# A change to a kernel

A Trainium2 kernel in Tile. Each change is traced through the code before it is run; then its result is given, and at the end why.

## The inputs

From the reference program:

~~~python
kernel_name = 'mk_gnn_resnorm_d2_gnn_r8_443f5c'
~~~

The reference program's inputs, by name, type and shape:

~~~text
x: float32 [12500, 128]
src: int32 [200000]
dst: int32 [200000]
edge_attr_16: float32 [200000, 16]
edge_type_9: int32 [200000]
L0_gnn_W_msg: float32 [128, 128]
L0_gnn_b_msg: float32 [128]
L0_gnn_edge_embed: float32 [9, 128]
L0_gnn_W_ih: float32 [384, 128]
L0_gnn_W_hh: float32 [384, 128]
L0_gnn_b_ih: float32 [384]
L0_gnn_b_hh: float32 [384]
L1_gnn_enc_w0: float32 [16, 128]
L1_gnn_enc_b0: float32 [128]
L1_gnn_w1_0: float32 [128, 256]
L1_gnn_b1_0: float32 [256]
L1_gnn_g0: float32 [256]
L1_gnn_be0: float32 [256]
L1_gnn_rm0: float32 [256]
L1_gnn_rv0: float32 [256]
L1_gnn_w2_0: float32 [256, 128]
L1_gnn_b2_0: float32 [128]
L1_gnn_enc_w: float32 [2, 16, 128]
L1_gnn_enc_b: float32 [2, 128]
L1_gnn_w1: float32 [2, 256, 256]
L1_gnn_b1: float32 [2, 256]
L1_gnn_g: float32 [2, 256]
L1_gnn_be: float32 [2, 256]
L1_gnn_rm: float32 [2, 256]
L1_gnn_rv: float32 [2, 256]
L1_gnn_w2: float32 [2, 256, 128]
L1_gnn_b2: float32 [2, 128]
~~~

## The kernel

This version passes the check below. Parts that the changes do not touch are left out, as marked.

~~~python
from contextlib import ExitStack
from itertools import chain
import concourse.bass as bass
import concourse.tile as tile
from concourse import mybir
from concourse._compat import with_exitstack
F32 = mybir.dt.float32
BF16 = mybir.dt.bfloat16
I32 = mybir.dt.int32
U16 = mybir.dt.uint16
AF = mybir.ActivationFunctionType
OP = mybir.AluOpType
# ... lines 13 to 16 left out
NT = 9
DE = 16
EPS = 1e-5
P = 128
NB = -(-N // P)
NPAD = NB * P
NW = NB + 2
H3 = 3 * H
SL = 32
CW = NB * SL
NTL = -(-CW // P)
TC = NTL + 1
TG = 3
GROUPS = -(-NTL // TG)
# ... lines 31 to 36 left out
CELL = 5
PLANS = (Plan("C", IC, 5),)
RT = sum(p.rt for p in PLANS)
TW = CELL + NTL
assert PLANS[0].rt <= CELL and CELL % 2 == NTL % 2 == 1
# ... lines 42 to 56 left out
LR = 3584
EW = 1 + 3 * DE
EA = 1 + DE
E6 = 6 * EA
NTX = NT + 1
LCAP = 1567 * P
# ... lines 63 to 67 left out
assert EP * EC == E and all(p.ic % (4 * TG) == 0 for p in PLANS)
assert LCAP >= E and (LCAP + 8 * P) // P % LW == 0 and NW % ZE == NW % ZO == 0
assert LR * RW >= E + NB * NQ * (RW - 1) and LR % 2 == 0
@with_exitstack
def gnn_kernel(ctx: ExitStack, tc: tile.TileContext, x, xx, src, dst, ea, et, w_msg, w_ihT, w_hhT, b_msg,
               emb, b_ih, b_hh, encT, w1, w2, b2, bnp, out):
    nc = tc.nc
    PSUM = bass.MemoryType.PSUM
    def dram(name, shape, dtype=F32):
        return nc.dram_tensor(name, shape, dtype, kind="Internal").ap()
    srt = {k: dram(f"sorted{k}", (FRONT + SN,)) for k in "AB"}
    lists = {k: dram(f"list{k}", (LCAP + 8 * P, 1), I32) for k in "AC"}
    lists["B"] = dram("listB", ((LR + NQ * P) * RW, 1), I32)
    tables = [dram(f"table{i}", (P * NW, H3), BF16) for i in range(4)]
    ovf = [dram("ovf0", (P * NW, H + NTX))] + [dram(f"ovf{i}", (P * NW, H)) for i in (1, 2, 3)]
    ovfe = dram("ovfe", (P * NW, EA))
    x1d = dram("x1", (P, NB, H))
    def by_node(t, b0, n):
        return t.rearrange("(p b) f -> p b f", b=NW)[:, b0:b0 + n, :]
    inrow = [dram(f"inrow{i}", (NB, n), BF16) for i, n in enumerate((CW, CW))]
    outrow0 = dram("outrow0", (NB, CW), BF16)
    typerow = dram("typerow", (NB, CW), BF16)
    eaTd = dram("eaT", (E6, NPAD), BF16)
# ... lines 91 to 96 stand in the diff
    iota = ctile([P, P], "iota")
    G.iota(iota, pattern=[[1, P]], base=0, channel_multiplier=0, allow_small_or_imprecise_dtypes=True)
    pidx = ctile([P, 1], "pidx")
    G.iota(pidx, pattern=[[0, 1]], base=0, channel_multiplier=1, allow_small_or_imprecise_dtypes=True)
    diff = ctile([P, P], "ident")
    G.iota(diff, pattern=[[1, P]], base=0, channel_multiplier=-1, allow_small_or_imprecise_dtypes=True)
    before = ctile([P, P], "before")
    V.tensor_scalar(before, diff, 0.0, None, op0=OP.is_gt)
    after = ctile([P, P], "after")
    V.tensor_scalar(after, diff, 0.0, None, op0=OP.is_lt)
    ident = diff
    V.tensor_scalar(ident, diff, 0.0, None, op0=OP.is_equal)
    identb = ctile([P, P], "identb", BF16)
    V.tensor_copy(identb, ident)
# ... lines 111 to 113 left out
    V.tensor_scalar(iotab, iota, -200.0, None, op0=OP.add)
    w = {}
    def rsqrt(to, var, shape, pool):
        v = pool.tile(shape, F32, name="rs_v")
        r = pool.tile(shape, F32, name="rs_r")
        q = pool.tile(shape, F32, name="rs_q")
        V.tensor_scalar(v, var, EPS, None, op0=OP.add)
# ... lines 121 to 124 left out
        V.tensor_scalar(r, r, 0.5, None, op0=OP.mult)
        V.reciprocal(to, r)
    def load_weights():
        q = nc.scalar
        with tc.tile_pool(name="wtmp", bufs=1, side="right") as wp:
            def part(name, shape, ap):
                t = wp.tile(shape, F32, name=name)
# ... lines 132 to 149 left out
            for i, ke in enumerate((0, 2, 4)):
                we.append(part(f"we{i}", [P, 2 * H], w1[ke * P:(ke + 1) * P, :]))
# ... lines 152 to 154 left out
            A.copy(w["wa"], ps[:, 0:3 * H])
# ... lines 156 to 159 left out
            ew = wp.tile([NTX, 4 * H], F32, name="ew")
# ... lines 161 to 166 left out
            q.dma_start(ew[NT:NTX, :], bs)
# ... lines 168 to 191 left out
            six = wp.tile([NTX, 6, NTX], F32, name="six")
            V.tensor_copy(six, ident[:NTX, None, :NTX].to_broadcast([NTX, 6, NTX]))
            ps = pss.tile([P, 512], F32, name="split")
            T.matmul(ps[:6 * NTX, :], six.rearrange("p a b -> p (a b)"), ew, start=True, stop=True)
            yield
            stacked("ew", ps[:6 * NTX, :], masks(NTX), 6 * NTX, 4 * H)
            ec = wp.tile([H, 3, 6, EA], F32, name="ec")
            V.tensor_copy(ec, ec1[:, :, None, :].to_broadcast([H, 3, 6, EA]))
# ... lines 200 to 216 left out
    def layer_weights(i):
# ... lines 218 to 222 left out
        nc.scalar.dma_start(w["b2"], b2[i:i + 1, :].to_broadcast([P, H]))
    def blanks():
# ... lines 225 to 227 left out
        for k in "ABC":
            n = lists[k].shape[0] // P
            c = LW if n % LW == 0 else 512
            t = lists[k].rearrange("(p r c) o -> p r (c o)", p=P, c=c)
            q.dma_start(t, pads[:, None, :c].to_broadcast([P, n // c, c]))
# ... lines 233 to 242 left out
    def sorter(bufs, end):
# ... lines 244 to 253 left out
        def exchange(c, first, cd, halved=False):
            nonlocal cur
            n = SC // 2
            if halved and c < 10:
                for h in range(2):
                    hs = slice(h * n, (h + 1) * n)
                    exchanged(bufs[cur][:, hs], bufs[1 - cur][:, hs], c, first, cd)
            else:
                exchanged(bufs[cur], bufs[1 - cur], c, first, cd)
# ... lines 263 to 274 left out
        def turn():
            nonlocal cur
            a, b = bufs[cur], bufs[1 - cur]
            for q in range(2):
# ... lines 279 to 282 left out
                A.copy(b[:, q * 1024:(q + 1) * 1024], ps.rearrange("p a b -> p (a b)"))
# ... lines 284 to 301 left out
        return bufs[cur]
    cols = ctx.enter_context(tc.tile_pool(name="cols", bufs=1))
    XC = 7
    assert all(p.rt <= XC for p in PLANS)
    def xtiles(n):
        return [xpool.tile([P, XC, H3], BF16, name=f"x{k}") for k in range(n)]
    def piece(xt, b):
        return xt[b // XC][:, b % XC, :]
# ... lines 310 to 312 left out
    typecol = cols.tile([P, NB, TC], BF16, name="typecol")
# ... lines 314 to 324 left out
    V.tensor_scalar(sel, iota[:NB, :4 * NTL].rearrange("p (t r) -> p r t", r=4), pidx[:NB], None, op0=OP.is_equal)
    pre = ExitStack()
    pst = pre.enter_context(tc.tile_pool(name="pst", bufs=2, space=PSUM))
    pss = pre.enter_context(tc.tile_pool(name="pss", bufs=2, space=PSUM))
    kp = pre.enter_context(tc.tile_pool(name="keysA", bufs=1, side="right"))
# ... lines 330 to 332 left out
    kb = ExitStack()
    kbp = kb.enter_context(tc.tile_pool(name="keysB", bufs=1, side="right"))
    keys = {k: [p.tile([P, SC], F32, name=f"key{k}{i}") for i in range(2)] for k, p in (("A", kp), ("B", kbp))}
    sbb = kbp.tile([EP, EC], BF16, name="sbb")
    dbb = kbp.tile([EP, EC], BF16, name="dbb")
    hs = ExitStack()
    hp, hp2 = (hs.enter_context(tc.tile_pool(name=f"hist{n}", bufs=n, side="right")) for n in (1, 2))
    ints = ExitStack()
    ip = ints.enter_context(tc.tile_pool(name="ints", bufs=1, side="right"))
# ... lines 342 to 353 left out
    G.iota(eid, pattern=[[1, EC]], base=0, channel_multiplier=EC)
    for t in (*outcol, typecol, slcol):
# ... lines 356 to 359 left out
    def key_b():
        V.tensor_single_scalar(sb, srci, 7, op=OP.logical_shift_right)
        V.tensor_single_scalar(srci, srci, P - 1, op=OP.bitwise_and)
        V.tensor_scalar(neg, sb, float(-NEG), None, op0=OP.add)
        V.tensor_single_scalar(neg, neg, 31, op=OP.arith_shift_right)
        A.copy(sbb, sb)
        V.scalar_tensor_tensor(sb, neg, -62.0, sb, op0=OP.mult, op1=OP.add)
        V.tensor_scalar(sb, sb, -35.0, None, op0=OP.add)
        V.scalar_tensor_tensor(eid, srci, 18, eid, op0=OP.logical_shift_left, op1=OP.bitwise_or)
        V.scalar_tensor_tensor(eid, sb, 25, eid, op0=OP.logical_shift_left, op1=OP.bitwise_or)
        V.tensor_tensor(keys["B"][0][:EP, :EC].bitcast(I32), eid, neg, op=OP.bitwise_xor)
        signed("B")
    def key_a():
        V.tensor_single_scalar(eid, dsti, P - 1, op=OP.bitwise_and)
        V.tensor_single_scalar(dsti, dsti, 7, op=OP.logical_shift_right)
        A.copy(dbb, dsti)
        yield
        V.tensor_scalar(eti, eti, 0.0, float(NT - 1), op0=OP.max, op1=OP.min)
        V.scalar_tensor_tensor(eti, eid, 4, eti, op0=OP.logical_shift_left, op1=OP.bitwise_or)
        V.scalar_tensor_tensor(eti, dsti, 18, eti, op0=OP.logical_shift_left, op1=OP.bitwise_or)
        V.scalar_tensor_tensor(eti, srci, 11, eti, op0=OP.logical_shift_left, op1=OP.bitwise_or)
        V.scalar_tensor_tensor(eti, sb, 25, eti, op0=OP.logical_shift_left, op1=OP.bitwise_or)
        V.tensor_tensor(keys["A"][0][:EP, :EC].bitcast(I32), eti, neg, op=OP.bitwise_xor)
        signed("A")
        V.tensor_scalar(sgn, pidx, float(NEG), None, op0=OP.is_lt)
# ... lines 385 to 389 left out
    def pieces3(v, to, n, cols):
        ps = pss.tile([P, 512], F32, name="split")
        T.matmul(ps[:n, :cols], ident[:n, :n], v, start=True, stop=False, skip_group_check=True)
        for k in range(3):
            A.copy(to(k), ps[:n, :cols])
            if k < 2:
                T.matmul(ps[:n, :cols], nidentb[:n, :n], to(k), start=False, stop=(k == 1), skip_group_check=True)
    def first_table():
        with tc.tile_pool(name="xsplit", bufs=2, side="right") as sp:
# ... lines 399 to 404 left out
            for k in range(NB // XC):
                then = load(k + 1) if k + 1 < NB // XC else None
                for b0 in range(0, XC, 4):
                    bs = slice(b0, min(b0 + 4, XC))
                    pieces3(xf[:, bs, :], lambda i: X[k][:, bs, i * H:(i + 1) * H], P, (bs.stop - b0) * H)
                    if bs.stop == XC:
                        nc.sync.dma_start(by_node(tables[0], k * XC, XC), X[k])
# ... lines 412 to 415 left out
    cps = psa.tile([P, 512], F32, name="acc")
    class Sizes:
        def __init__(self):
            one, self.oap = hp, hp2
            self.iof = one.tile([EP, NB, HC], BF16, name="iof")
            V.tensor_copy(self.iof, iota[:EP, :NB, None].to_broadcast([EP, NB, HC]))
            self.bias = one.tile([EP, NB], F32, name="bias")
            V.tensor_scalar(self.bias, iota[:EP, :NB], 0.5, None, op0=OP.add)
# ... lines 424 to 429 left out
            for t in self.ot:
                for q in range(1, NQ):
                    G.tensor_copy(t[:, NB + q - 1, :], quarter[:, q:q + 1].to_broadcast([EP, HT]))
# ... lines 433 to 445 left out
        def vector(self):
# ... lines 447 to 450 left out
            V.tensor_tensor(oa, self.iof, sbb[:, None, k * HC:(k + 1) * HC].to_broadcast([EP, NB, HC]),
                            op=OP.is_equal)
            self.oa.append(oa)
# ... lines 454 to 464 left out
    def starts():
# ... lines 466 to 473 left out
        rps = psa.tile([P, 512], F32, name="acc")
# ... lines 475 to 487 left out
        V.tensor_scalar(start, incl, rst, None, op0=OP.add)
    def added(k, lst, width, sources, target, pool_name, ahead=0, side="right", part=None):
        def group(lp, at):
# ... lines 491 to 511 left out
            V.tensor_tensor(bitsv, key.bitcast(I32), neg, op=OP.bitwise_xor)
            top = small("top")
            V.tensor_scalar(top, bitsv, 25, 127, op0=OP.logical_shift_right, op1=OP.bitwise_and)
            V.scalar_tensor_tensor(top, neg, 62.0, top, op0=OP.mult, op1=OP.add)
            V.tensor_scalar(top, top, 35.0, None, op0=OP.add)
            def field(shift, mask):
                f = small(f"f{shift}")
                V.tensor_scalar(f, bitsv, shift, mask, op0=OP.logical_shift_right, op1=OP.bitwise_and)
                return f
            node, rows = sources(top, field, lp)
            nodef = small("nodef", F32)
            V.tensor_copy(nodef, node)
            diag = lp.tile([P, P], F32, name="diag")
            V.tensor_scalar(diag, ident, nodef, None, op0=OP.mult)
# ... lines 526 to 537 stand in the diff
            V.tensor_tensor(same, same, after, op=OP.mult)
            dup = small("dup", F32)
            V.tensor_reduce(dup, same, axis=AX.X, op=OP.add)
            V.tensor_scalar(dup, dup, 0.0, None, op0=OP.is_equal)
            rest = small("rest", F32)
            V.tensor_scalar(rest, pidx, float(NW), float(NB + 1), op0=OP.mult, op1=OP.add)
            V.tensor_sub(nodef, nodef, rest)
            to = small("to")
            V.scalar_tensor_tensor(to, nodef, dup, rest, op0=OP.mult, op1=OP.add)
            G.indirect_dma_start(out=target, in_=cur, in_offset=None,
                                 out_offset=bass.IndirectOffsetOnAxis(ap=to, axis=0))
            yield
        if part is not False:
            groups = nc.values_load(count[lst][:, 1:2], min_val=0, max_val=LR // 2 if lst == "B" else LCAP // P,
                                    skip_runtime_bounds_check_because="it counts groups of the edges")
            with tc.tile_pool(name=pool_name, bufs=1, side="right") as lp:
                with tc.For_i(0, groups, 1) as g:
                    for _ in group(lp, lists[lst][ahead * P:, :][bass.ds(g * P, P), :]):
                        pass
        if ahead and part is not True:
            yield
            with tc.tile_pool(name=pool_name + "a", bufs=1, side=side) as lp:
                for g in range(ahead):
                    yield from group(lp, lists[lst][g * P:(g + 1) * P, :])
    def spill(i, part=None):
        def sources(top, field, lp):
# ... lines 564 to 568 left out
            x3 = lp.tile([P, H3], BF16, name="x3")
            G.indirect_dma_start(out=x3, out_offset=None, in_=tables[i],
                                 in_offset=bass.IndirectOffsetOnAxis(ap=frm, axis=0))
            rows = lp.tile([P, H + NTX], F32, name="rows")
# ... lines 573 to 578 left out
            V.tensor_scalar(rows[:, H:], iota[:, :NTX], t, None, op0=OP.is_equal)
            return to, rows
        if i < 2:
            return added("A", "A", H if i else H + NTX, sources, ovf[i], f"spill{i}", 2, part=part)
# ... lines 583 to 613 left out
    def add_up(b, at):
        if b % XC == 0:
            owns.append(owp.tile([P, XC, EA], F32, name="own"))
            nc.sync.dma_start(owns[-1], by_node(ovfe, b, XC))
        own = owns[-1][:, b % XC, :]
        oh = eop.tile([P, P, WC], BF16, name="eoh")
        a3 = attr3[b % 2]
        for f0 in range(0, P, P // 2):
            if f0 == 0:
                A.copy(a3[:, :, 1:EA], at)
                V.tensor_sub(at, at, a3[:, :, 1:EA])
            else:
                A.copy(a3[:, :, EA:EA + DE], at)
                V.tensor_sub(a3[:, :, EA + DE:], at, a3[:, :, EA:EA + DE])
            V.tensor_tensor(oh[:, f0:f0 + P // 2, :], iotas[:, f0:f0 + P // 2, :WC],
# ... lines 629 to 635 stand in the diff
            yield
        V.tensor_add(own, own, ps[:, :EA])
        V.tensor_add(own[:, 1:], own[:, 1:], ps[:, EA:EA + DE])
        V.tensor_add(own[:, 1:], own[:, 1:], ps[:, EA + DE:EW])
        yield
        if early:
            yield
            yield
        if b % XC < XC - 1:
            return
        own = owns[-1]
        own6 = ow6.tile([P, XC, 6, EA], BF16, name="own6")
        times = lambda n: own[:, :, None, :].to_broadcast([P, XC, n, EA])
        V.tensor_copy(own6[:, :, 0:3, :], times(3))
        V.tensor_sub(own, own, own6[:, :, 0, :])
        yield
# ... lines 652 to 658 stand in the diff
            yield
        eT = ow6.tile([E6, XC * P], BF16, name="ownT")
        A.copy(eT, pt[:E6, :XC * P])
        nc.sync.dma_start(eaTd[:, (b - XC + 1) * P:(b + 1) * P], eT)
        summed.extend(range(b - XC + 1, b + 1))
        yield
    summed = []
    owns = []
    sorting = [True]
    def stored(k, i):
        nc.sync.dma_start(srt[k][FRONT:FRONT + SN].rearrange("(p c) -> p c", p=P), keys[k][i])
    def runs(to, k, idx, n):
        G.indirect_dma_start(out=to, out_offset=None, in_=srt[k][None, :],
                             in_offset=bass.IndirectOffsetOnAxis(ap=idx, axis=1))
    def windows():
        with tc.tile_pool(name="windows", bufs=1, side="right") as lp:
            wins = [lp.tile([NB, WE], F32, name=f"win{q}") for q in range(NQ)]
            num, mask = (lp.tile([NB, WE], U16, name=n) for n in ("num", "mask"))
            G.iota(num, pattern=[[1, WE]], base=0, channel_multiplier=0)
# ... lines 678 to 683 left out
            def turnedw(to, copy):
                for t0 in range(0, WN, 4):
# ... lines 686 to 689 left out
                    copy(to[:, :, t0:t0 + n].rearrange("p b t -> p t b"), ps[:, :n, :NB])
# ... lines 691 to 708 left out
            turnedw(slcol, A.copy)
            for _ in range(4):
                yield
    class Beyond:
# ... lines 713 to 715 left out
            self.left, self.at, self.row, self.has, self.spare = (t(n, [NQ]) for n in ("left", "at", "row", "has", "spare"))
            self.n, self.vf, self.rowi = t("n", [NQ], I32), t("vf", [RW]), t("rowi", [NQ], I32)
            self.val = t("val", [NQ, RW], I32)
        def count(self):
            left, at, row, n = self.left, self.at, self.row, self.n
            V.tensor_scalar(at, upto[:, :NQ], float(WE), None, op0=OP.max)
            V.tensor_sub(left, upto[:, 1:], at)
            V.tensor_scalar(left, left, 0.0, None, op0=OP.max)
            V.tensor_tensor(at, at, startB, op=OP.add)
            V.tensor_scalar(n, left, float(RW - 1), None, op0=OP.add)
            V.tensor_single_scalar(n, n, RW.bit_length() - 1, op=OP.logical_shift_right)
            rows = self.lp.tile([P, 1 + NQ], F32, name="nrows")
            V.memset(rows, 0.0)
            V.tensor_copy(rows[:NB, 1:], n)
# ... lines 730 to 736 stand in the diff
            V.tensor_scalar(self.spare, iota[:NB, :NQ], float(P), pidx[:NB], op0=OP.mult, op1=OP.add)
            V.tensor_scalar(self.spare, self.spare, float(LR), None, op0=OP.add)
            V.tensor_copy(row[:, 0:1], ps[:NB, 0:1])
            for q in range(1, NQ):
                V.tensor_add(row[:, q:q + 1], row[:, q - 1:q], rows[:NB, q:q + 1])
            c = count["B"]
            m = self.lp.tile([1, 2], F32, name="m")
            V.tensor_reduce(m[:, 0:1], ps[0:1, 128:256], axis=AX.X, op=OP.max)
            V.tensor_scalar(c[:, 0:1], m[:, 0:1], -1.0, 0.0, op0=OP.add, op1=OP.max)
            V.tensor_scalar(c[:, 1:2], ps[0:1, 1:2], 1.0 - 2 * BG, 0.0, op0=OP.add, op1=OP.max)
            V.tensor_single_scalar(c[:, 1:2], c[:, 1:2], 1, op=OP.logical_shift_right)
        def round(self):
            V.tensor_scalar(self.has, self.left, 0.0, None, op0=OP.is_gt)
            V.tensor_sub(self.row, self.row, self.spare)
# ... lines 751 to 755 left out
            for q in range(NQ):
                V.tensor_scalar(self.vf, iota[:NB, :RW], self.left[:, q:q + 1], None, op0=OP.is_lt)
                V.scalar_tensor_tensor(self.vf, iota[:NB, :RW], self.at[:, q:q + 1], self.vf, op0=OP.add, op1=OP.mult)
# ... lines 759 to 772 left out
    class Listed:
        def __init__(self):
            self.stack = ExitStack()
            self.lp = self.stack.enter_context(tc.tile_pool(name="listed", bufs=1, side="right"))
# ... lines 777 to 779 left out
            self.prev = t("prev", SL)
# ... lines 781 to 790 left out
        def mark(self, ahead):
            back, same, at, key, n = self.back, self.same, self.at, self.keys, SL
            V.tensor_scalar(self.minus, iota, -1.0, None, op0=OP.mult)
            V.memset(self.prev[0:1, :], PADF)
            nc.sync.dma_start(self.prev[1:P, :], key[0:P - 1, SC - n:])
            V.tensor_tensor(same[:, n:], key[:, n:].bitcast(I32), key[:, :SC - n].bitcast(I32), op=OP.bitwise_xor)
            yield
            V.tensor_tensor(same[:, :n], key[:, :n].bitcast(I32), self.prev.bitcast(I32), op=OP.bitwise_xor)
            V.tensor_single_scalar(same, same, 18, op=OP.logical_shift_right)
            V.tensor_scalar(back, same, 0.0, None, op0=OP.is_equal)
            yield
            V.scalar_tensor_tensor(back, key, PADF, back, op0=OP.is_lt, op1=OP.mult)
            V.tensor_reduce(self.num, back, axis=AX.X, op=OP.add)
# ... lines 804 to 810 stand in the diff
            np_ = len(PLANS)
            over, each = self.lp.tile([NB, NB], F32, name="over"), self.lp.tile([NB, 1 + np_], F32, name="each")
            V.tensor_scalar(over, cnt, float(-SL), 0.0, op0=OP.add, op1=OP.max)
            V.tensor_reduce(each[:, 0:1], over, axis=AX.X, op=OP.add)
            V.memset(self.two, 0.0)
            V.tensor_copy(self.two[:NB, 0:1], each[:, 0:1])
            for q, p in enumerate(PLANS):
                wa, eq, hq, left, spot = p.rt * P, each[:, q + 1:q + 2], held[:, q:q + 1], self.left[q], self.spot[q]
                V.tensor_reduce(eq, over[:, :p.ic], axis=AX.X, op=OP.add)
                V.memset(left, 0.0)
                V.memset(spot, 0.0)
                V.tensor_scalar(hq, beyond[:, q:q + 1], -1.0, float(wa), op0=OP.mult, op1=OP.add)
                V.tensor_scalar(hq, hq, 0.0, float(OV), op0=OP.max, op1=OP.min)
# ... lines 824 to 832 left out
            V.tensor_scalar(self.spare, iota[:, 0:8], float(P), pidx, op0=OP.mult, op1=OP.add)
            V.tensor_scalar(self.spare, self.spare, float(LCAP), None, op0=OP.add)
            V.tensor_tensor(self.step, iota[:, 0:8], self.spare, op=OP.subtract)
# ... lines 836 to 838 left out
            V.tensor_reduce(self.most[:, 0:1], ps[0:1, 128:256], axis=AX.X, op=OP.max)
# ... lines 840 to 847 left out
            for q, p in enumerate(PLANS):
                most, cq, spot = self.most[:, 2 + q:3 + q], count[p.lst], self.spot[q]
                V.tensor_add(spot[:NB, 1:2], ps[:NB, 2:3], held[:, q:q + 1])
                V.tensor_reduce(most, ps[0:1, 256 + q * P:256 + (q + 1) * P], axis=AX.X, op=OP.max)
# ... lines 852 to 875 left out
        def more(self):
            n8 = iota[:, 0:8]
# ... lines 878 to 913 left out
    class Slots:
        def __init__(self):
            self.pool, self.two, self.three = (ctx.enter_context(tc.tile_pool(name=f"slots{n}", bufs=n))
                                               for n in (1, 2, 3))
            self.cells = {}
        def gather(self, c):
# ... lines 920 to 922 left out
            self.cells[c] = t = self.three.tile([NB, CB * SL], F32, name="cells")
            for k in range(n):
                runs(t[:, k * SL:(k + 1) * SL], "A", start[:, c * CB + k:c * CB + k + 1], SL)
        def decode(self, c):
# ... lines 927 to 929 left out
            cells, bs, m = self.cells.pop(c), slice(b0, b0 + n), n * SL
            ci = cells.bitcast(I32)[:, :m]
            tile_of = lambda name, d=BF16, pool=self.pool: pool.tile([NB, CB * SL], d, name=name)
# ... lines 933 to 935 left out
            as3 = lambda t: t[:, :m].rearrange("p (b s) -> p b s", s=SL)
            by_dst = lambda d: d.rearrange("d (s k) -> s d k", k=SL)
            V.tensor_tensor(as3(valid), iota[:NB, None, :SL].to_broadcast([NB, n, SL]),
                            cnt[:, bs, None].to_broadcast([NB, n, SL]), op=OP.is_lt)
            def field(to, shift, mask):
                V.tensor_scalar(fi[:, :m], ci, shift, mask, op0=OP.logical_shift_right, op1=OP.bitwise_and)
                V.tensor_scalar(to[:, :m], fi[:, :m], sgn[:NB], off[mask][:NB], op0=OP.mult, op1=OP.add)
            field(sl, 11, 127)
            nc.sync.dma_start(by_dst(inrow[0])[:, bs, :], as3(sl))
            yield
            field(dl, 4, 127)
            V.scalar_tensor_tensor(dm[:, :m], valid[:, :m], -200.0, dl[:, :m], op0=OP.mult, op1=OP.add)
            field(ty, 0, 15)
# ... lines 949 to 955 stand in the diff
                        T.matmul(ps[r * SL:(r + 1) * SL, (x * CB + k) * NTL:(x * CB + k + 1) * NTL],
                                 t[:, k * SL:(k + 1) * SL], sel[:, r, :], start=True, stop=True, skip_group_check=True)
                T.matmul(ps[k * SL:(k + 1) * SL, 256:256 + NB], sm[:, k * SL:(k + 1) * SL], identb[:NB, :NB],
                         start=True, stop=True, skip_group_check=True)
            for x, to in enumerate((outcol[0], typecol)):
                A.copy(to[:, bs, :NTL], ps[:, x * CB * NTL:(x * CB + n) * NTL].rearrange("p (b t) -> p b t", b=n))
            m = n * SL
            A.copy(outcol[1][:m, :, CELL + c], ps[:m, 256:256 + NB])
            yield
        def rows(self):
            pool = self.pool
            place = cols.tile([NB, OV], I32, name="place")
            G.indirect_dma_start(out=place, out_offset=None, in_=lists["A"].rearrange("r o -> o r"),
# ... lines 969 to 987 left out
            for q, p in enumerate(PLANS):
                left = pool.tile([NB, XC], F32, name="leftrow")
                at = pool.tile([NB, XC], I32, name="atrow")
                V.tensor_scalar(left, iota[:NB, :XC], float(-P), beyond[:, q:q + 1], op0=OP.mult, op1=OP.add)
                V.tensor_copy(at, start[:, p.ic:p.ic + 1].to_broadcast([NB, XC]))
                V.scalar_tensor_tensor(at, iota[:NB, :XC], float(P), at, op0=OP.mult, op1=OP.add)
                for j in range(p.rt):
                    win = pool.tile([NB, P], F32, name="win")
                    runs(win, "A", at[:, j:j + 1], P)
                    yield
                    mask = pool.tile([NB, P], F32, name="mask")
                    V.tensor_scalar(mask, iota[:NB], left[:, j:j + 1], -200.0, op0=OP.is_ge, op1=OP.mult)
                    row, low = decoded(win, P, mask)
                    yield
                    if j == p.rt - 1:
                        use = pool.tile([NB, OV], F32, name="use")
                        V.tensor_scalar(use, iota[:NB, :OV], held[:, q:q + 1], float(OV), op0=OP.add, op1=OP.is_ge)
                        V.memset(mask[:, :OV], 0.0)
                        orow, olow = decoded(okey, OV, mask[:, :OV])
                        for t, o in ((row, orow), (low, olow)):
                            end = t[:, P - OV:]
                            V.tensor_sub(o[:, :OV], o[:, :OV], end)
# ... lines 1010 to 1016 stand in the diff
                    A.copy(outcol[1][:, :, p.row + j], ps[:, 128:128 + NB])
                    yield
    EN = mybir.EngineType
    by_hand = lambda *more: tc.manual_schedule(engines={EN.DVE, *more})
    b_sort, a_sort = sorter(keys["B"], 16), sorter(keys["A"], 18)
    with by_hand(EN.Activation, EN.PE):
        key_b()
        parts = key_a()
        next(parts)
        sizes, empty = Sizes(), blanks()
        sizes.vector()
        sizes.scalar(NB)
        for _ in parts:
            pass
        ints.close()
        zp = hs.enter_context(tc.tile_pool(name="blank", bufs=1, side="right"))
        zb = zp.tile([P, 2, H3], BF16, name="zb")
        z1 = zp.tile([P, ZO, H + NTX], F32, name="z1")
# ... lines 1035 to 1042 left out
        def count_on(n, what):
            if what == "turn" or n % 4 == 0:
                sizes.vector()
            if n % 4 == 3:
                next(empty, None)
            sizes.scalar(8)
            sizes.tensor(12)
        for n, what in enumerate(b_sort):
            count_on(n, what)
            if n == 24:
                V.tensor_copy(iotas, iotab[:, :, None].to_broadcast([P, P, TC]))
        stored("B", 0)
        n = 0
        while not sizes.done():
# ... lines 1057 to 1062 left out
    hs.close()
    kb.close()
    eap = ctx.enter_context(tc.tile_pool(name="attrs", bufs=2))
    owp = ctx.enter_context(tc.tile_pool(name="own", bufs=2))
    ow6 = ctx.enter_context(tc.tile_pool(name="own6", bufs=1))
    eop = ctx.enter_context(tc.tile_pool(name="attr1h", bufs=1))
# ... lines 1069 to 1071 left out
    xpool = ctx.enter_context(tc.tile_pool(name="xpool", bufs=1))
    X = xtiles(NB // XC)
# ... lines 1074 to 1084 left out
    lp = ExitStack()
    with by_three():
        win = windows()
        next(win)
        edges = Beyond(lp.enter_context(tc.tile_pool(name="beyond", bufs=1, side="right")))
# ... lines 1090 to 1093 left out
    lp.close()
# ... lines 1095 to 1097 left out
    with by_three():
# ... lines 1099 to 1121 left out
        sorting.append(False)
        stored("A", 1)
        slots = Slots()
        for c in range(3):
            slots.gather(c)
        la = Listed()
        listing = la.mark(2)
        next(listing)
        decoding = chain(*(slots.decode(c) for c in range(2)))
        for _ in range(4):
            next(decoding, None)
            next(listing)
    la.general()
    with by_three():
        for _ in listing:
            pass
        for _ in decoding:
# ... lines 1139 to 1145 stand in the diff
    dp = ctx.enter_context(tc.tile_pool(name="dense", bufs=2))
    dq = ctx.enter_context(tc.tile_pool(name="dense1", bufs=1))
    lnp = ctx.enter_context(tc.tile_pool(name="ln", bufs=1))
    four = {}
    def split3(y, i, b0, last):
        k = b0 % 4
        if k == 0:
            four["x3"] = dq.tile([P, 4, H3], BF16, name="x3")
        x4 = four["x3"]
        x3 = x4[:, k:k + 2, :]
        r = dq.tile([P, 2, H], F32, name="r3")
        A.copy(x3[:, :, 0:H], y)
        V.tensor_sub(r, y, x3[:, :, 0:H])
        A.copy(x3[:, :, H:2 * H], r)
# ... lines 1160 to 1192 left out
    def gru(i, b0, s):
        q = b0 // 2
        if q % 2 == 0:
            four["xx"] = dq.tile([P, 2, 2, 2 * H], F32, name="xx")
            m = min(2, NB // 2 - q)
            nc.sync.dma_start(four["xx"][:, :m], xx[:, q:q + m])
        xb = four["xx"][:, q % 2, 0, :].rearrange("p (b f) -> p b f", b=2)
        xt = four["xx"][:, q % 2, 1, :]
        yield
        c6 = dq.tile([P, 2, 6, NTX], BF16, name="c6")
        v = s[:, :, H:]
        times = lambda n: v[:, :, None, :].to_broadcast([P, 2, n, NTX])
        V.tensor_copy(c6[:, :, 0:3, :], times(3))
        V.tensor_sub(v, v, c6[:, :, 0, :])
        V.tensor_copy(c6[:, :, 3:5, :], times(2))
# ... lines 1208 to 1214 stand in the diff
                        c6[:, k, :, :].rearrange("p a b -> p (a b)"), identb)
        sT = dq.tile([P, 2 * P], F32, name="sT")
        V.tensor_copy(sT, pt[:, :256])
        cT = dq.tile([E6, 4 * P], BF16, name="cT")[:6 * NTX, :2 * P]
        A.copy(cT, pt[:6 * NTX, 256:384].bitcast(BF16))
        yield
        yield
        yield
        gates = dq.tile([P, 2, 2 * H], F32, name="gates")
# ... lines 1224 to 1230 stand in the diff
            A.activation(gates[:, k, :], pg[:, H:3 * H], AF.Sigmoid)
            V.tensor_mul(n[:, k, :], gates[:, k, 0:H], pg[:, 3 * H:])
            V.tensor_add(n[:, k, :], n[:, k, :], pg[:, 0:H])
            yield
            yield
            yield
        A.activation(n, n, AF.Tanh)
        yield
        y, k, whole = rows_of(b0)
        d = dq.tile([P, 2, H], F32, name="r3")
        V.tensor_sub(d, xb, n)
        V.tensor_mul(d, d, gates[:, :, H:])
        V.tensor_add(n, n, xb)
        V.tensor_add(y[:, k:k + 2, :], n, d)
        if whole:
            yield from layernorm(y, *whole, False)
    def gin(i, b0, s):
        yield
        k4 = b0 % 4
        if k4 == 0:
            m = min(4, NB - b0)
            while len(summed) < b0 + m:
                next(attr)
            four["eT"] = dq.tile([E6, 4 * P], BF16, name="cT")
            nc.sync.dma_start(four["eT"][:, :m * P], eaTd[:, b0 * P:(b0 + m) * P])
            if i == 3:
                four["xx"] = dq.tile([P, 2, 2, 2 * H], F32, name="xx")
                nc.sync.dma_start(four["xx"][:, 0].rearrange("p a (b f) -> p (a b) f", b=2)[:, :m, :], x1d[:, b0:b0 + m, :])
            else:
# ... lines 1260 to 1273 stand in the diff
            T.matmul(ph[:, m, :], w["w1"][:, ms], sT, start=True, stop=False)
            T.matmul(ph[:, m, :], w[f"wc_{i - 1}"][:, ms], eT, start=False, stop=True)
        for m in range(2):
            A.activation(h1[:, m, :], ph[:, m, :], AF.Relu, bias=w["shift"][:, i - 1, m:m + 1],
# ... lines 1278 to 1284 stand in the diff
                T.matmul(po[:, ks], h1[:, m, ks], w["w2"][:, m, :], start=(m == 0), stop=(m == 1))
        bias = w["b2"][:, None, :].to_broadcast([P, 2, H])
        po3 = po[:, :256].rearrange("p (b f) -> p b f", b=2)
        if i < 3:
            o = four["o"][:, k4:k4 + 2, :]
            V.tensor_add(o, po3, bias)
            yield
            V.tensor_scalar(o, o, 0.0, None, op0=OP.max)
            split3(o, i + 1, b0, b0 + 2 == NB)
            if k4 or b0 + 2 == NB:
                nc.sync.dma_start(by_node(ovf[i + 1], b0 - k4, k4 + 2), four["o"][:, :k4 + 2, :])
        else:
            y, k, whole = rows_of(b0)
            xb = four["xx"][:, 0].rearrange("p a (b f) -> p (a b) f", b=2)[:, k4:k4 + 2, :]
            V.tensor_add(xb, xb, bias)
            V.tensor_add(y[:, k:k + 2, :], po3, xb)
            if whole:
                yield from layernorm(y, *whole, True)
# ... lines 1303 to 1309 stand in the diff
            nb, tiles, c0, tw, cell, row, rt = NB, NTL, a * (CELL - 1), TC, a, 0, 0
        else:
            nb, tiles, c0, tw, cell, row, rt = p.ic, p.cells, 0, p.width, CELL, p.row, p.rt
# ... lines 1313 to 1319 stand in the diff
        lp = stack.enter_context(tc.tile_pool(name=f"late{i}", bufs=2, side="right"))
        first = []
        inrs = []
        per = 1 if i < 2 else 2
        def slots_of(o):
            n = nb * SL
            inr = rp.tile([P, 2 * IC * SL], BF16, name="inr")[:, :per * n]
            inr = inr.rearrange("p (b c) -> p b c", c=n)
            nc.sync.dma_start(inr, inrow[a][None, o:o + per, :n].to_broadcast([P, per, n]))
            inrs.append(inr)
        def one_hots(o):
            if o == 0:
                slots_of(0)
# ... lines 1333 to 1335 left out
            ready.append((g, st))
            yield
            V.tensor_scalar(g[:, :nb * SL], inr[:, o % per, :nb * SL], pidx, None, op0=OP.is_equal)
# ... lines 1339 to 1341 left out
            for f0 in range(0, P, P // 4):
                V.tensor_tensor(st[:, f0:f0 + P // 4, :], iotas[:, f0:f0 + P // 4, :tw],
                                outcol[a][:, o, None, c0:c0 + tw].to_broadcast([P, P // 4, tw]), op=OP.is_equal)
                yield
        ring = [xpool.tile([P, XC, H3], BF16, name=f"x{xf + k}") for k in range(rb)]
# ... lines 1347 to 1357 left out
            asked += 1
        def tick():
            if work and next(work[0], "end") == "end":
                work.pop(0)
        ready = []
        row_slots = slots.rows() if cells_only else None
        for _ in range(rb * rt):
            fetch()
        for _ in one_hots(0):
            pass
        s = None
        picked = []
        sums = {}
# ... lines 1371 to 1378 stand in the diff
        def scatter_row(o, st, j):
            if 0 <= j < rt:
                T.matmul(sums[o][:, :H3], st[:, :, row + j], place(o * rt + j), start=False, stop=False,
                         skip_group_check=True)
        def finish(o):
            nonlocal s
            acc = sums.pop(o)
            if o % 4 == 0:
                s = dp.tile([P, 4, H + NTX], F32, name="s")[:, :, :wid - 2 * H]
                if o >= LATE:
                    m = min(4, NB - o)
                    nc.sync.dma_start(s[:, :m, :], by_node(ovf[i], o, m))
            so = s[:, o % 4, :]
            if o < LATE:
                A.copy(so[:, :H], acc[:, 0:H])
                if cells_only:
                    A.copy(so[:, H:], acc[:, H3:wid])
            else:
                V.tensor_add(so[:, :H], so[:, :H], acc[:, 0:H])
                if cells_only:
                    V.tensor_add(so[:, H:], so[:, H:], acc[:, H3:wid])
            V.tensor_add(so[:, :H], so[:, :H], acc[:, H:2 * H])
            V.tensor_add(so[:, :H], so[:, :H], acc[:, 2 * H:H3])
            if o % 2:
                v = s[:, o % 4 - 1:o % 4 + 1, :]
                dense = (gru if cells_only else gin)(i, o - 1, v)
                if o >= LATE:
                    work.append(dense)
                else:
                    first.append(with_spilled(o - 1, v, dense))
                    if o == LATE - 1:
                        work.extend(first)
        def with_spilled(b0, v, dense):
            t = lp.tile([P, 2, H + NTX], F32, name="late")[:, :, :wid - 2 * H]
# ... lines 1413 to 1417 left out
        def add_up_to(n):
            early = 0
            while len(picked) > n:
                o, st, e, k = picked.pop(0)
                if k == groups - 1:
                    scatter_row(o, st, k - 1)
                scatter(o, st, e, k)
                if k < groups - 1:
                    scatter_row(o, st, k - 1)
                if k == groups - 1:
                    finish(o)
                    if len(picked) > n:
                        tick()
                        early = 1
            return early
        for o in range(NB):
            g, st = ready.pop(0)
            pieces = one_hots(o + 1) if o + 1 < NB else iter(())
            if cells_only:
                if o % CB == 0:
# ... lines 1438 to 1464 stand in the diff
                next(pieces, None)
                if cells_only:
                    if k in (2, 6):
                        next(chunk, None)
                    if o >= 8 and k == 4:
                        next(row_slots, None)
                due += rate / groups
                if due >= 1:
                    G.tensor_copy(token, e[0:1, 0, 0:1])
                    next(attr, None)
                    due -= 1
                if (o * groups + k) % 2 == 0:
                    continue
                for _ in range(2 + (len(work) > 1) - add_up_to(2)):
                    tick()
            for _ in pieces:
                pass
        add_up_to(0)
        while work:
            tick()
# ... lines 1485 to 1491 stand in the diff
                (nc.sync if k % 2 else nc.scalar).dma_start(
                    X[k], by_node(tables[i], k * XC, XC))
        if i:
            layer_weights(i - 1)
# ... lines 1496 to 1502 stand in the diff
PADF = 4.253537192415332e+37
def kernel(**inputs):
    import numpy as np
    import concourse.bacc as bacc
    from concourse.bass_utils import run_bass_kernel_spmd as run
    a = {k: np.asarray(v) for k, v in inputs.items()}
    g = lambda k: a["L0_gnn_" + k]
    q = lambda k: a["L1_gnn_" + k]
    bnp = np.stack([np.stack([q(k + "0") if k != "b1" else q("b1_0"), q(k)[0], q(k)[1]])
                    for k in ("g", "be", "rm", "rv", "b1")], axis=1)
    bnp = bnp.reshape(3, 5, 2, P).transpose(3, 0, 1, 2)
    encT = np.stack([np.concatenate([q("enc_b0")[None], q("enc_w0")]).T] +
                    [np.concatenate([q("enc_b")[i][None], q("enc_w")[i]]).T for i in range(2)], axis=1)
# ... lines 1516 to 1528 left out
    for name, v in ins.items():
        arrays[f"in_{name}"] = np.ascontiguousarray(v)
        args.append(nc.dram_tensor(f"in_{name}", v.shape, mybir.dt.from_np(v.dtype), kind="ExternalInput").ap())
    args.append(nc.dram_tensor("out_0", (P, NB, H), F32, kind="ExternalOutput").ap())
# ... lines 1533 to 1536 left out
~~~

## The check

Each version is built for the chip and then run in the instruction-level simulator with its race detector on. The run must end, and the outputs must be finite and agree with the reference within bounds. A version can fail by a data race, a semaphore race, a deadlock, NaN or inf, wrong values, a read of memory that it has not written, or a refusal by the build. The simulator fills memory that was never written with NaN and refuses most reads of bytes that still belong to an earlier tile. Tile gives a tile its slot at its first write; tiles of one tag take their slots in the order in which the code first writes them, while other ready work may be reordered; a deadlock over slots is found when the kernel is built. The race detector takes semaphore waits and drains, with what follows from them, as order. Queue order serves between TensorE's matmuls and transposes, except in the row-tile case below; on another engine it does not order a compute instruction's write after an earlier compute instruction's read, whatever the distance. It also counts as data races, when nothing orders them, two engines on one PSUM bank and 32-partition quadrant, reads included; two matmuls from different row tiles of one tiling mode into one bank and quadrant; and two Pool instructions in which different Q7 cores both read or both write the same 16 partitions, the cores being counted from each operand's start partition. A wait on an engine's compute instruction covers its earlier compute instructions. Most reads of SBUF or PSUM bytes last written under another tensor's name are refused, padding included.

## Change 1, to the kernel above

~~~diff
--- before.py
+++ after.py
@@ -91,6 +91,10 @@
     const = ctx.enter_context(tc.tile_pool(name="const", bufs=1))
     psa = ctx.enter_context(tc.tile_pool(name="psa", bufs=1, space=PSUM))
     psd = ctx.enter_context(tc.tile_pool(name="psd", bufs=1, space=PSUM))
+    psds, psd_at = [psd], [0]
+    def dense_bank(shape, dtype, name):
+        psd_at[0] += 1
+        return psds[psd_at[0] % len(psds)].tile(shape, dtype, name=name)
     def ctile(shape, name, dtype=F32):
         return const.tile(shape, dtype, name=name)
     V, A, G, T = nc.vector, nc.scalar, nc.gpsimd, nc.tensor
@@ -526,12 +530,12 @@
             cur = lp.tile([P, width], F32, name="cur")
             G.indirect_dma_start(out=cur, out_offset=None, in_=target,
                                  in_offset=bass.IndirectOffsetOnAxis(ap=node, axis=0))
-            ps = psd.tile([P, 512], F32, name="d")
+            ps = dense_bank([P, 512], F32, name="d")
             T.matmul(ps[:, 0:P], ones, diag, start=True, stop=True)
             yield
             same = diag
             V.tensor_scalar(same, ps[:, 0:P], nodef, None, op0=OP.is_equal)
-            ps2 = psd.tile([P, 512], F32, name="d")
+            ps2 = dense_bank([P, 512], F32, name="d")
             T.matmul(ps2[:, :width], same, rows, start=True, stop=True)
             yield
             V.tensor_add(cur, cur, ps2[:, :width])
@@ -629,7 +633,7 @@
                             slcol[:, b, None, :].to_broadcast([P, P // 2, WC]), op=OP.is_equal)
             yield
         early = sorting[-1]
-        ps = psa.tile([P, 512], F32, name="acc") if early else psd.tile([P, 512], F32, name="d")
+        ps = psa.tile([P, 512], F32, name="acc") if early else dense_bank([P, 512], F32, name="d")
         for t in range(WN):
             T.matmul(ps[:, :EW], oh[:, :, t], a3[:, t, :], start=(t == 0), stop=(t == WN - 1))
         if early:
@@ -652,7 +656,7 @@
         V.tensor_copy(own6[:, :, 3:5, :], times(2))
         V.tensor_sub(own6[:, :, 5, :], own, own6[:, :, 3, :])
         yield
-        pt = psa.tile([P, 1024], BF16, name="acc") if early else psd.tile([P, 1024], BF16, name="d")
+        pt = psa.tile([P, 1024], BF16, name="acc") if early else dense_bank([P, 1024], BF16, name="d")
         for k in range(XC):
             T.transpose(pt[:E6, k * P:(k + 1) * P], own6[:, k, :, :].rearrange("p a b -> p (a b)"), identb)
         if early:
@@ -730,7 +734,7 @@
             V.tensor_reduce(rows[:NB, 0:1], rows[:NB, 1:], axis=AX.X, op=OP.add)
             most = self.lp.tile([P, 1], F32, name="most")
             V.tensor_reduce(most, rows[:, 1:], axis=AX.X, op=OP.max)
-            ps = psd.tile([P, 512], F32, name="d")
+            ps = dense_bank([P, 512], F32, name="d")
             T.matmul(ps[:, 0:1], before, rows[:, 0:1], start=True, stop=True)
             T.matmul(ps[:, 1:2], ones, rows[:, 0:1], start=True, stop=True)
             T.transpose(ps[0:1, 128:256], most, ident)
@@ -804,7 +808,7 @@
             for c in range(0, SC, P):
                 V.scalar_tensor_tensor(at[:, c:c + P], self.minus, float(SC - c), back[:, c:c + P], op0=OP.add, op1=OP.mult)
             yield
-            ps = psd.tile([P, 512], F32, name="d")
+            ps = dense_bank([P, 512], F32, name="d")
             T.matmul(ps[:, 0:1], before, self.num, start=True, stop=True)
             T.matmul(ps[:, 1:2], ones, self.num, start=True, stop=True)
             T.transpose(ps[0:1, 128:256], self.num, ident)
@@ -949,7 +953,7 @@
             nc.sync.dma_start(inrow[1][:, b0 * SL:(b0 + n) * SL], dl[:, :m])
             V.scalar_tensor_tensor(sm[:, :m], valid[:, :m], -200.0, sl[:, :m], op0=OP.mult, op1=OP.add)
             yield
-            ps = psd.tile([P, 512], F32, name="d")
+            ps = dense_bank([P, 512], F32, name="d")
             for k in range(n):
                 for x, t in enumerate((dm, ty)):
                     for r in range(4):
@@ -1010,7 +1014,7 @@
                             V.tensor_tensor(o[:, :OV], o[:, :OV], use, op=OP.mult)
                             V.tensor_add(end, end, o[:, :OV])
                         yield
-                    ps = psd.tile([P, 512], F32, name="d")
+                    ps = dense_bank([P, 512], F32, name="d")
                     T.transpose(ps[:, :NB], row, ident[:NB, :NB])
                     T.transpose(ps[:, 128:128 + NB], low, ident[:NB, :NB])
                     A.copy(rowcol[:, :, p.kept + j], ps[:, :NB])
@@ -1139,7 +1143,6 @@
             pass
     la.stack.close()
     pre.close()
-    psg = ctx.enter_context(tc.tile_pool(name="psg", bufs=2, space=PSUM))
     rp = ctx.enter_context(tc.tile_pool(name="rows", bufs=1))
     ohp = ctx.enter_context(tc.tile_pool(name="onehot", bufs=2))
     ep = ctx.enter_context(tc.tile_pool(name="edges", bufs=4))
@@ -1208,7 +1211,7 @@
         V.tensor_sub(c6[:, :, 5, :], v, c6[:, :, 3, :])
         yield
         yield
-        pt = psd.tile([P, 512], F32, name="d")
+        pt = dense_bank([P, 512], F32, name="d")
         for k in range(2):
             T.transpose(pt[:, k * P:(k + 1) * P], s[:, k, 0:H], ident)
             T.transpose(pt[:6 * NTX, 256:384].bitcast(BF16)[:, k * P:(k + 1) * P],
@@ -1224,7 +1227,7 @@
         n = dq.tile([P, 4, H], F32, name="n")[:, 0:2, :]
         for k in range(2):
             ks = slice(k * P, (k + 1) * P)
-            pg = psd.tile([P, 512], F32, name="d")
+            pg = dense_bank([P, 512], F32, name="d")
             T.matmul(pg, cT[:, ks], w["ew"], start=True, stop=False, skip_group_check=True)
             T.matmul(pg[:, 0:3 * H], sT[:, ks], w["wa"], start=False, stop=False, skip_group_check=True)
             T.matmul(pg[:, H:], xt[:, ks], w["whh"], start=False, stop=True, skip_group_check=True)
@@ -1260,14 +1263,14 @@
                 four["o"] = dq.tile([P, 4, H], F32, name="n")
         yield
         eT = four["eT"][:, k4 * P:(k4 + 2) * P]
-        pt = psd.tile([P, 512], F32, name="d")
+        pt = dense_bank([P, 512], F32, name="d")
         for k in range(2):
             T.transpose(pt[:, k * P:(k + 1) * P], s[:, k, 0:H], ident)
         sT = dq.tile([P, 2 * P], F32, name="sT")
         V.tensor_copy(sT, pt[:, :256])
         yield
         yield
-        ph = psd.tile([P, 2, 2 * P], F32, name="d")
+        ph = dense_bank([P, 2, 2 * P], F32, name="d")
         h1 = dq.tile([P, 2, 2 * P], F32, name="gates")
         for m in range(2):
             ms = slice(m * P, (m + 1) * P)
@@ -1278,7 +1281,7 @@
                          scale=w["scale"][:, i - 1, m:m + 1])
         yield
         yield
-        po = psd.tile([P, 512], F32, name="d")
+        po = dense_bank([P, 512], F32, name="d")
         for k in range(2):
             ks = slice(k * P, (k + 1) * P)
             for m in range(2):
@@ -1303,7 +1306,7 @@
     token = ctile([1, 1], "token", BF16)
     LATE, BEHIND = 4, 8
     assert PLANS[0].rt == -(-PLANS[0].cells // TG) - 1
-    def layer(i, rate):
+    def layer(i, rate, psg):
         cells_only = i == 0
         a, p = int(i > 0), PLANS[0]
         if i < 2:
@@ -1313,7 +1316,10 @@
         xf = -(-nb // XC)
         rb = NB // XC - xf
         wid = H3 + (NTX if cells_only else 0)
-        groups = -(-tiles // TG)
+        sizes = [3, 2] * (tiles // 5) if i < 2 else [TG] * (tiles // TG)
+        assert sum(sizes) == tiles
+        groups = len(sizes)
+        first_of = [sum(sizes[:k]) for k in range(groups)]
         work = []
         due = -8 if cells_only else 0
         stack = ExitStack()
@@ -1371,8 +1377,8 @@
         def scatter(o, st, e, k):
             if k == 0:
                 sums[o] = psa.tile([P, 512], F32, name="acc")
-            for j in range(min(TG, tiles - TG * k)):
-                t = TG * k + j
+            for j in range(sizes[k]):
+                t = first_of[k] + j
                 m = P if t < NTL - 1 else P // 2
                 T.matmul(sums[o][:, :wid], st[:m, :, cell + t], e[:m, j, :wid], start=(t == 0),
                          stop=(t == tiles - 1), skip_group_check=True)
@@ -1438,27 +1444,19 @@
                     slots.gather(o // CB + 3)
                     chunk = slots.decode(o // CB + 2)
             for k in range(groups):
-                n = min(TG, tiles - TG * k)
-                pg = psg.tile([P, TG, 512], F32, name="g")
-                m = P
+                n = sizes[k]
+                pg = psg[k % len(psg)].tile([P, n, 512], F32, name="g")
                 for j in range(n):
                     for c in range(4):
-                        b = (TG * k + j) * 4 + c
-                        if b < NB:
-                            T.matmul(pg[c * SL:(c + 1) * SL, j, :H3], g[:, b * SL:(b + 1) * SL], piece(X, b),
-                                     start=True, stop=True)
-                        else:
-                            m = P // 2
+                        b = min((first_of[k] + j) * 4 + c, NB - 1)
+                        T.matmul(pg[c * SL:(c + 1) * SL, j, :H3], g[:, b * SL:(b + 1) * SL], piece(X, b),
+                                 start=True, stop=True)
                 e = ep.tile([P, TG, H3 + NTX], BF16, name="e")
-                if n == TG and k % 2 == 0:
-                    A.copy(e[:, :2, :H3], pg[:, :2, :H3])
-                    V.tensor_copy(e[:, 2, :H3], pg[:, 2, :H3])
-                else:
-                    A.copy(e[:m, :n, :H3], pg[:m, :n, :H3])
+                A.copy(e[:, :n, :H3], pg[:, :, :H3])
                 if cells_only:
-                    t = TG * k
-                    V.tensor_tensor(e[:m, :n, H3:], iota[:m, None, :NTX].to_broadcast([m, n, NTX]),
-                                    typecol[:m, o, t:t + n, None].to_broadcast([m, n, NTX]), op=OP.is_equal)
+                    t = first_of[k]
+                    V.tensor_tensor(e[:, :n, H3:], iota[:, None, :NTX].to_broadcast([P, n, NTX]),
+                                    typecol[:, o, t:t + n, None].to_broadcast([P, n, NTX]), op=OP.is_equal)
                 picked.append((o, st, e, k))
                 if k:
                     fetch()
@@ -1485,7 +1483,13 @@
         for _ in row_slots or ():
             pass
         stack.close()
+    banks = ExitStack()
     for i in range(4):
+        if i in (0, 2):
+            psg = [banks.enter_context(tc.tile_pool(name=f"psg{n}", bufs=1 if i == 0 else 2, space=PSUM))
+                   for n in ((3, 2) if i == 0 else (4,))]
+            if i == 0:
+                psds.append(banks.enter_context(tc.tile_pool(name="psd2", bufs=1, space=PSUM)))
         if i:
             X = xtiles(-(-(NB if i == 1 else PLANS[0].ic) // XC))
             for k in range(len(X)):
@@ -1496,7 +1500,10 @@
         for _ in spill(i, None if i else False):
             pass
         with tc.manual_schedule(engines={EN.Pool}):
-            layer(i, (7.25, 7.25, 0, 0)[i])
+            layer(i, (7.25, 7.25, 0, 0)[i], psg)
+            if i % 2:
+                banks.close()
+                del psds[1:]
         if i == 1:
             for _ in attr:
                 pass
~~~

### Trace

**Step 1. Hunks in order.**
- a. `psds = [psd]` and `dense_bank` are added; the counter rotates "d" tiles over the pools in `psds`.
- b. `added`, `add_up`, `Beyond.count`, `Listed.mark`, `decode`, `rows`: each `psd.tile(..., name="d")` becomes `dense_bank`.
- c. The global `psg` pool (bufs=2, PSUM) is removed.
- d. `gru` (`pt`, `pg`) and `gin` (`pt`, `ph`, `po`) use `dense_bank`.
- e. `layer` takes `psg`; `sizes`, `groups` and `first_of` replace the fixed TG split.
- f. `scatter` uses `sizes[k]` and `first_of[k]`.
- g. Gather loop: `pg` is `[P, n, 512]` from `psg[k % len(psg)]`, `b` is clamped to NB-1, one full ScalarE copy, `typecol` read on all P partitions.
- h. Layer loop: pools "psg3", "psg2" (bufs 1) and "psd2" open at i=0; "psg4" (bufs 2) opens at i=2; `banks.close()` runs after odd layers.

**Step 2. Constants.** The definitions of N, H and IC are left out. `NB // XC` with XC=7, `NB // 2`, and `m = P if t < NTL - 1 else P // 2` require NB to be a multiple of 14 with NB mod 4 = 2, so NB is 14, 42, 70 or 98. NTL = ceil(NB/4) is then 4, 11, 18 or 25. `CELL % 2 == NTL % 2 == 1` leaves 11 or 25. `key_b` folds the block number with -62 and -35, and 62+35 = 97 = NB-1, which fits NB=98 and NTL=25. `T.matmul(pg, cT[:, ks], w["ew"])` with `w["ew"]` `[6 * NTX, 4 * H]` into 512 columns gives H=128 and H3=384.

**Step 3. Does `assert sum(sizes) == tiles` hold?** For i<2, tiles=25: `[3, 2] * 5` sums to 25, groups=10 (9 before). `first_of` = 0, 3, 5, 8, ..., 20, 23. For i≥2, `p.ic % (4 * TG) == 0`. The definition of `p.cells` is left out. The gather reads block `b = t*4 + c` of the `nb = p.ic` blocks, and the assert in `layer`'s preamble gives ceil(cells/3)-1 = rt. With `Plan("C", IC, 5)` as rt=5, cells is 18 and ic 72; 18 divides by 3, groups=6, as before.

**Step 4. PSUM banks.** The Trainium skill, "PSUM — Partial Sum Buffer", gives 8 banks of 2 KiB per partition.
- Before: psa 1 + psd 1 + psg 2×3 = 8.
- Layers 0 and 1: psa 1 + psd 1 + psg3 3 + psg2 2 + psd2 1 = 8. `pre.close()` has released pst and pss earlier.
- Pool pairing: k even has n=3 and takes `psg[0]` (psg3); k odd has n=2 and takes `psg[1]` (psg2).
- Layers 2 and 3: the pool name "psg4" suggests 4 banks × 2 = 8, plus 2, which would overflow. The tile is `[P, n, 512]` with n = TG = 3, so it takes 6 banks and the total is 8. The 4 appears only in the name.

**Step 5. The clamped `b`.** Last group, k=9: tiles 23 and 24. For j=1, b = 96, 97, min(98,97)=97, min(99,97)=97.
- `g[:, 97*32:98*32]` ends at 3136 = nb*SL, inside what `V.tensor_scalar(g[:, :nb * SL], ...)` writes.
- `piece(X, 97)` is `X[13][:, 6, :]`, a loaded block.
- All four quadrants of `pg[:, 1, :H3]` are written, so `A.copy(e[:, :n, :H3], pg[:, :, :H3])` reads only written bytes.
- The duplicates sit on partitions 64–127 of tile 24. `scatter` takes `m = P // 2` at t=24, so they never enter a sum.
- Tile 23 holds b = 92..95, all real. At i≥2 the largest b is 71 and the clamp is idle.

**Step 6. Bank conflicts in the gather.** All four matmuls have K=128 and differ only in output quadrant, so they are column tiles of one row tile. The removed split `A.copy` / `V.tensor_copy` leaves one reader of `pg`. With bufs=1, group k+2 writes psg3 only after the copy of group k releases the tile. Tile generates that wait. The copy needs a slot of `e` (bufs=4), which `scatter` frees. `add_up_to(2)` runs when `o*groups + k` is odd and leaves 2 picked; two more groups bring the count to 4, which equals bufs. With groups=10 every odd k drains, the same every-second-group rhythm as before, so the fifth `e` is never requested before an older one's scatter is written.

**Step 7. `typecol` on all partitions.** `typecol[:, o, 24]` is now read on partitions 64–127. `decode` writes `A.copy(to[:, bs, :NTL], ps[:, ...])` on all P partitions, from matmuls over `r in range(4)` that cover every quadrant. A loop `for t in (*outcol, typecol, slcol):` also touches the tile, with its body left out. The bytes are written; `is_equal` yields finite values, and `scatter` skips those rows.

**Step 8. `scatter` and the work hung on k.** t runs 0..24 in order, `start` at t=0, `stop` at t=24 (k=9, j=1). For i<2, rt=0, so `scatter_row` issues nothing. `k in (2, 6)` still occurs twice per o and `k == 4` once. `due += rate / groups` still sums to `rate` per o. `if k: fetch()` runs 9 times instead of 8 per o; the body of `fetch` is left out, and with rt=0 no rows are placed. Ticks per o rise from about 4.5 to 5 rounds, which only advances `work` sooner. `gin` waits for its data by `while len(summed) < b0 + m`.

**Step 9. Does any psd2 tile outlive `banks.close()`?**
- `layer` ends with `while work: tick()` and drains `row_slots`.
- `attr` can be suspended at the end of layer 1. With `early` false, `ps` in `add_up` is allocated, written and read by three `V.tensor_add` with no yield between, since that yield is under `if early`. The same holds for `pt` up to `A.copy(eT, pt[...])`.
- After `del psds[1:]`, the index `% 1` selects psd, so the remaining `attr` work and layers 2–3 use psd alone.
- `group` in `added` holds `ps` across a yield, but the loop drains `spill` fully before `layer`. The layer tail, lines 1485 onward, is only partly printed.

**Step 10. Slot cycles and loops.** Two single-slot pools replace one, so each tile waits on an earlier tile of its own pool, a subset of the earlier waits. Inside `For_i`, `ps` and `ps2` now land in different pools; each is written and read within the body. Each accumulation group (`pg` in `gru`, `po` in `gin`) stays in one tile and begins with `start=True`. Every reader reads columns its own tile's matmuls wrote, so no result depends on which bank is chosen.

**Step 11. Pool nesting.** `banks` opens before `layer`'s `stack`, which closes first. `banks.close()` runs inside `manual_schedule`, as `stack.close()` does. PSUM pools close in reverse order above psa and psd. psg4 reuses the six freed banks after their releases, and each `pg` is matmul-written before it is read.

**Step 12. Weighing.** No fault was followed to a failure. The riskiest new access is the full-partition copy of `pg` for tile 24. It is closed by `b = min(..., NB - 1)` for the write and by `m = P if t < NTL - 1 else P // 2` for the use. Residual risk lies in the unprinted `fetch`, `p.cells` and the layer tail. The forecast is a pass.

Verdict before the run: it passes the check (chance of passing: 77 in 100).

### Result

The version passed the check. It also gave the right result on a Trainium2 chip.

## Why change 1 passed

A near version read memory that it had not written, or went out of bounds:

~~~text
RuntimeError: Attempt to read data for psum tensor g_7637 (id: 148) accessed memory that's potentially conflicting with
  - g_7604 (line 1448, id: 146)
~~~

From that version to this one:

~~~diff
--- before.py
+++ after.py
@@ -1449,8 +1449,7 @@
                 for j in range(n):
                     for c in range(4):
-                        b = (first_of[k] + j) * 4 + c
-                        if b < NB:
-                            T.matmul(pg[c * SL:(c + 1) * SL, j, :H3], g[:, b * SL:(b + 1) * SL], piece(X, b),
-                                     start=True, stop=True)
+                        b = min((first_of[k] + j) * 4 + c, NB - 1)
+                        T.matmul(pg[c * SL:(c + 1) * SL, j, :H3], g[:, b * SL:(b + 1) * SL], piece(X, b),
+                                 start=True, stop=True)
                 e = ep.tile([P, TG, H3 + NTX], BF16, name="e")
                 A.copy(e[:, :n, :H3], pg[:, :, :H3])
~~~

The riskiest new access is `A.copy(e[:, :n, :H3], pg[:, :, :H3])`, which reads all 128 partitions of `pg`. The old code cut that read to `pg[:m, ...]` with `m = P // 2` in the last group. With NB=98 (inferred, not printed), the last group holds tiles 23 and 24, and tile 24 has blocks 96 to 99, of which 98 and 99 do not exist.

`b = min((first_of[k] + j) * 4 + c, NB - 1)` keeps the read legal. The matmuls for c=2 and c=3 repeat block 97, so partitions 64–127 of `pg[:, 1, :H3]` are written under this tile's name. `m = P if t < NTL - 1 else P // 2` in `scatter` keeps those duplicates out of the sums.

The near version skipped these two matmuls under `if b < NB:` and kept the full copy. The deciding rule comes from the check: most reads of SBUF or PSUM bytes last written under another tensor's name are refused, this copy's read among them. The message names reader `g_7637` and the earlier `g_7604`, likely a previous `pg` in the single slot of psg2. On a chip `scatter` would likely have ignored those stale rows too (not run).

The trace in hindsight. Step 5 decided it: it ran tile 24 with b = 96, 97, 97, 97, found all four quadrants written and the duplicates dropped by `m = P // 2`. Three side remarks are false, and none of them touches the verdict. Step 2's list of values for NB misses 126, whose NTL of 32 is even and so drops out as well. Step 9 calls the layer tail partly printed, but lines 1485 to 1491 stand in the diff in full. Step 10 says that `ps` and `ps2` inside `For_i` now land in different pools, which holds only while `psds` has two entries; from i=2 on `psd` is alone and both use it. Steps 2 and 3 inferred NB=98, H=128, ic=72 and cells=18 from asserts and constants, the definitions of N, H, IC and `p.cells` being left out. Step 8 rested on the unprinted `fetch` and step 11 on the builder accepting `banks.close()` inside `manual_schedule`. The pass shows that none of these hid a fault, and neither did the 8-bank totals of step 4 or the four `e` slots of step 6.

To carry over. When a change widens the copy out of a PSUM tile from a partial partition range to the whole tile, run the ragged last group by hand and check that a matmul writes every quadrant and bank that the copy reads. Then check that the consumer drops the filler rows.
